# A change to a kernel

A Trainium2 kernel in Tile for eight cores. Each change is traced through the code before it is run; then its result is given, and at the end why.

## The inputs

From the reference program:

~~~python
kernel_name = 'mk_seq_postln_d1_jaxref_r4_9e5422'
~~~

The reference program's inputs, by name, type and shape, before any split over the cores:

~~~text
L0_attn_x: bfloat16 [4, 1024, 512]
L0_attn_Wq_sem: bfloat16 [512, 512]
L0_attn_Wk_sem: bfloat16 [512, 128]
L0_attn_Wq_geo: bfloat16 [512, 512]
L0_attn_Wk_geo: bfloat16 [512, 128]
L0_attn_Wv: bfloat16 [512, 256]
L0_attn_Wo: bfloat16 [1024, 512]
L0_attn_logit_scale: bfloat16 [16]
L0_ffn_SU_ug: bfloat16 [512]
L0_ffn_SU_dp: bfloat16 [2048]
L0_ffn_Wscale_ug: bfloat16 [4096]
L0_ffn_Wscale_dp: bfloat16 [512]
L0_ffn_W_up: bfloat16 [2048, 512]
L0_ffn_W_gate: bfloat16 [2048, 512]
L0_ffn_W_down: bfloat16 [512, 2048]
~~~

## The kernel

This version passes the check below.

~~~python
import numpy as np
import ml_dtypes
import concourse.bass as bass
import concourse.tile as tile
from concourse import mybir
from contextlib import ExitStack
F32 = mybir.dt.float32
BF = mybir.dt.bfloat16
ACT = mybir.ActivationFunctionType
ALU = mybir.AluOpType
AX = mybir.AxisListType
ALL8 = ("core_a", "core_b", "hbm")
NEG = -1.0e9
def input_shard_spec():
    return {
        "L0_attn_x": (("core_a", "core_b"), None, None),
        "L0_ffn_W_up": (ALL8, None),
        "L0_ffn_W_gate": (ALL8, None),
        "L0_ffn_W_down": (ALL8, None),
        "L0_ffn_Wscale_dp": (ALL8,),
    }
def _bf(a):
    return np.ascontiguousarray(np.asarray(a, np.float32).astype(ml_dtypes.bfloat16))
C_ID, C_H, C_HN, C_DS, C_M4, C_M8, C_M2, C_VM, C_END = 0, 128, 256, 384, 400, 404, 412, 414, 478
T_C, T_K, T_QR, T_M, T_LM, T_END = 0, 432, 560, 1584, 1632, 2144
def _tables():
    t = {}
    inv = 1.0 / 10000.0 ** (np.arange(0, 32, 2, dtype=np.float64) / 32)
    h1 = np.array([[1.0]])
    for _ in range(7):
        h1 = np.block([[h1, h1], [h1, -h1]])
    p = np.arange(128)
    c = np.zeros((128, C_END))
    c[:, C_ID : C_ID + 128] = np.eye(128)
    c[:, C_H : C_H + 128] = h1
    c[:, C_HN : C_HN + 128] = -h1
    c[p, C_DS + p % 16] = 1
    c[p, C_M4 + p // 32] = 1
    c[p, C_M8 + p // 16] = 1
    c[p, C_M2 + p // 64] = 1
    for j in range(8):
        c[p, C_VM + 8 * j + (2 * j + p // 64) % 8] = 1
    t["const"] = _bf(c)
    tri = np.where(p[None, :] <= p[:, None], 0.0, NEG)
    tb, ab = [], []
    for h in range(2):
        rem = [384 * h + 128 * j for j in range(3)] + [384 * (1 - h) + 128 * j for j in range(3)]
        loc = [768 + 128 * h, 768 + 128 * (1 - h)]
        m = np.zeros((128, T_END))
        cw = np.zeros((128, 6, 2, 33))
        for j, base in enumerate(rem):
            a = (base + p)[:, None] * inv[None, :]
            for b in range(2):
                sl = slice(64 * b, 64 * b + 64)
                cw[sl, j, b, 0:16] = np.cos(a[sl]) / 64
                cw[sl, j, b, 16:32] = np.sin(a[sl]) / 64
                cw[sl, j, b, 32] = 1 / 64
        m[:, 0:396] = cw.reshape(128, 396)
        m[:, 428] = 1 / 256
        k = []
        for base in loc:
            a = (base + p)[:, None] * inv[None, :]
            cc, ss = np.cos(a), np.sin(a)
            k.append(np.concatenate([cc, cc, -ss, ss], 1))
        m[:, T_K : T_K + 128] = np.stack(k, 1).reshape(128, 128)
        own = np.concatenate([384 * h + np.arange(384), loc[0] + p])
        ang = own[None, :] * inv[p % 16][:, None]
        m[:, T_QR : T_QR + 512] = np.cos(ang)
        m[:, T_QR + 512 : T_QR + 1024] = np.sin(ang)
        blk_end = np.concatenate([[s + 63, s + 127] for s in rem])
        a_ = np.ones((128, 4))
        b_ = np.zeros((128, 2))
        mk = np.zeros((128, 4, 12))
        for j, base in enumerate(rem[:3] + loc[:1]):
            pos = base + p
            mk[:, j] = np.where(blk_end[None, :] <= pos[:, None], 0.0, NEG)
            none = pos < 63
            a_[none, j] = 0.0
            if j == 0:
                b_[none] = [1 / 268.0, 256 / 268.0]
        m[:, T_M : T_M + 48] = mk.reshape(128, 48)
        m[:, T_LM : T_LM + 512] = np.concatenate([tri, np.full((128, 128), NEG if h == 0 else 0.0)] * 2, 1)
        tb.append(m)
        ab.append(np.concatenate([a_, b_], 1))
    t["tab"] = _bf(np.stack(tb))
    t["abtab"] = np.ascontiguousarray(np.stack(ab).astype(np.float32))
    return t
def kernel(tc, ins, outs):
    nc = tc.nc
    out = outs[0]
    tabs = {k: nc.inline_tensor(v, name="tb_" + k) for k, v in _tables().items()}
    V, S, G, PE, SY = nc.vector, nc.scalar, nc.gpsimd, nc.tensor, nc.sync
    pid = SY.partition_id()
    half = SY.snap(pid % 2)
    x_in = ins["L0_attn_x"]
    with ExitStack() as es:
        cst = es.enter_context(tc.sbuf_pool(name="cst", bufs=1))
        wk2 = es.enter_context(tc.sbuf_pool(name="wk2", bufs=2))
        ovp = es.enter_context(tc.sbuf_pool(name="ovp", bufs=1))
        psf = es.enter_context(tc.psum_pool(name="psf", bufs=5))
        psl = es.enter_context(tc.psum_pool(name="psl", bufs=3))
        def ps():
            return psf.tile([128, 512], F32, name="f")
        def pl_():
            return psl.tile([128, 512], F32, name="l")
        def pt():
            return ps()[:].bitcast(BF)
        def ptl():
            return pl_()[:].bitcast(BF)
        K = 1024
        OFF = dict(
            oall=0, wqs=0, qg=8 * K, ra=12 * K, rb=14 * K, wqG=16 * K, wT=20 * K, wkg=24 * K, wks=25 * K, wv=26 * K, z=28 * K,
            hB=32 * K, om=36 * K, bf0=32 * K, bf1=36 * K,
            hA=40 * K, wus=44 * K, wgs=46 * K, selS=48 * K, selG=49 * K, selA=50 * K,
        )
        def sb(shape, dt, name):
            if name in OFF:
                return ovp.tile(shape, dt, name=name, offset=OFF[name])
            return cst.tile(shape, dt, name=name)
        ET = mybir.EngineType
        es.enter_context(tc.manual_schedule(engines={ET.PE, ET.DVE, ET.Activation, ET.Pool}))
        const = sb([128, C_END], BF, "const")
        wus = sb([128, 2, 512], BF, "wus")
        wgs = sb([128, 2, 512], BF, "wgs")
        vec = sb([128, 16], BF, "vec")
        xa = sb([128, 8, 512], BF, "xa")
        xv = x_in[0]
        wkg = sb([128, 4, 128], BF, "wkg")
        wks = sb([128, 4, 128], BF, "wks")
        wv = sb([128, 4, 256], BF, "wv")
        tab = sb([128, T_END], BF, "tab")
        wqs = sb([128, 2, 4, 512], BF, "wqs")
        lsb = sb([128, 16], BF, "lsb")
        wds = sb([64, 16, 128], BF, "wds")
        abtab = sb([128, 6], F32, "abtab")
        wo = sb([128, 8, 512], BF, "wo")
        wsc = ins["L0_ffn_Wscale_ug"]
        def ldx(dst, start, n):
            SY.dma_start(out=dst, in_=xv[bass.ds(start, n * 128), :].rearrange("(j p) d -> p j d", p=128))
        def ldt(a, b):
            SY.dma_start(out=tab[:, a:b], in_=tabs["tab"][bass.ds(half, 1), :, a:b].rearrange("a p n -> p (a n)"))
        gpid = G.partition_id()
        ldx(xa[:, 3:4, :], half * 128 + 768, 1)
        S.dma_start(out=const[:], in_=tabs["const"][:, :])
        for nm, dst in (("L0_attn_Wk_geo", wkg), ("L0_attn_Wk_sem", wks), ("L0_attn_Wv", wv)):
            S.dma_start(out=dst[:], in_=ins[nm][:, :].rearrange("(p c) n -> p c n", c=4))
        ldx(xa[:, 7:8, :], half * (-128) + 896, 1)
        ldx(xa[:, 0:3, :], half * 384, 3)
        ldt(0, T_QR)
        ldx(xa[:, 4:7, :], half * (-384) + 384, 3)
        G.dma_start(out=lsb[:], in_=ins["L0_attn_logit_scale"][:].partition_broadcast(128))
        for u in range(2):
            G.dma_start(
                out=vec[:, 2 * u : 2 * u + 2], in_=wsc[bass.ds(gpid * 256 + 2048 * u, 256)].rearrange("(t p) -> p t", p=128)
            )
        G.dma_start(out=vec[:, 4:6], in_=ins["L0_ffn_SU_dp"][bass.ds(gpid * 256, 256)].rearrange("(t p) -> p t", p=128))
        G.dma_start(out=vec[:, 6:10], in_=ins["L0_ffn_SU_ug"][:].rearrange("(t p) -> p t", p=128))
        SY.dma_start(out=wqs[:, 1], in_=ins["L0_attn_Wq_geo"][:, :].rearrange("(p c) n -> p c n", c=4))
        ldt(T_QR, T_LM)
        SY.dma_start(out=wus[:], in_=ins["L0_ffn_W_up"][:, :].rearrange("(t p) n -> p t n", p=128))
        SY.dma_start(out=wgs[:], in_=ins["L0_ffn_W_gate"][:, :].rearrange("(t p) n -> p t n", p=128))
        SY.dma_start(out=wqs[:, 0], in_=ins["L0_attn_Wq_sem"][:, :].rearrange("(p c) n -> p c n", c=4))
        ldt(T_LM, T_END)
        SY.dma_start(out=wo[:], in_=ins["L0_attn_Wo"][:, :].rearrange("(c p) n -> p c n", p=128))
        SY.dma_start(out=wds[:].rearrange("p a n -> p (a n)"), in_=ins["L0_ffn_W_down"][:, :])
        G.dma_start(out=vec[0:64, 10:11], in_=ins["L0_ffn_Wscale_dp"][:].rearrange("(t p) -> p t", p=64))
        SY.dma_start(out=abtab[:], in_=tabs["abtab"][bass.ds(half, 1), :, :].rearrange("a p n -> p (a n)"))
        warm = sb([128, 1], F32, "warm")
        V.memset(warm[:], 0.0)
        S.activation(out=warm[:], in_=warm[:], func=ACT.Exp)
        wz = sb([128, 512], BF, "wz")
        V.memset(wz[:], 0.0)
        kT = sb([128, 4, 2, 256], BF, "kT")
        selA = sb([128, 4, 64], BF, "selA")
        selB = sb([128, 2, 8, 64], BF, "selB")
        V.memset(selA[:], 0.0)
        V.memset(selB[:], 0.0)
        V.memset(kT[:], 0.0)
        p = ps()
        for _ in range(11):
            PE.matmul(p[:], wz[:, 0:128], wz[:], start=True, stop=True)
        ident, hp, hn = (const[:, a : a + 128] for a in (C_ID, C_H, C_HN))
        hm4, hm8, hm2 = const[:, C_M4 : C_M4 + 4], const[:, C_M8 : C_M8 + 8], const[:, C_M2 : C_M2 + 2]
        wug = [sb([128, 8, 1024], BF, f"wug{s}") for s in range(2)]
        wd = sb([128, 8, 1024], BF, "wd")
        ces = ExitStack()
        cc = ces.enter_context(
            tc.collective(replica_groups=[list(range(8))], shared_outs=[wug[0][:], wug[1][:], wd[:]], sems=3)
        )
        selS = sb([128, 4, 4, 32], BF, "selS")
        idg = ident.rearrange("p (g d) -> p g d", g=4)
        G.tensor_copy(selS[:], idg.unsqueeze(2).to_broadcast([128, 4, 4, 32]))
        selG = sb([128, 2, 2, 2, 4, 16], BF, "selG")
        for ch in range(2):
            for s in range(2):
                src = idg[:, 2 * ch : 2 * ch + 2, 16 * s : 16 * s + 16]
                G.tensor_copy(selG[:, ch, s], src.unsqueeze(2).to_broadcast([128, 2, 4, 16]))
        G.tensor_copy(selA[:, :, 0:32], idg)
        for s in range(2):
            G.tensor_copy(selB[:, s, :, 32 + 16 * s : 48 + 16 * s], ident.rearrange("p (h d) -> p h d", h=8))
        lsc = sb([128, 16], F32, "lsc")
        S.activation(out=lsc[:], in_=lsb[:], func=ACT.Exp)
        V.tensor_scalar(out=lsc[:], in0=lsc[:], scalar1=float(1.0 / np.sqrt(32.0)), scalar2=None, op0=ALU.mult)
        def head_scale(mask, n, name):
            tmp = sb([128, 16 // n, n], F32, name + "t")
            V.tensor_tensor(
                out=tmp[:],
                in0=lsc[:].rearrange("p (a n) -> p a n", n=n),
                in1=mask.unsqueeze(1).to_broadcast([128, 16 // n, n]),
                op=ALU.mult,
            )
            r = sb([128, 16 // n], F32, name)
            V.tensor_reduce(out=r[:], in_=tmp[:], axis=AX.X, op=ALU.add)
            return r
        sc4, sc8 = head_scale(hm4, 4, "sc4"), head_scale(hm8, 8, "sc8")
        xT = sb([128, 4, 5, 128], BF, "xT")
        def xpose(slot, tl, eng):
            p = ptl() if slot > 2 else pt()
            for c in range(4):
                PE.transpose(p[:, 128 * c : 128 * c + 128], xa[:, tl, c::4], ident)
            src = p[:, 0:512].rearrange("p (c t) -> p c t", c=4)
            if eng is V:
                V.tensor_copy(xT[:, :, slot, :], src)
            else:
                S.copy(xT[:, :, slot, :], src)
        xpose(3, 3, V)
        xpose(4, 7, S)
        xpose(0, 0, V)
        xpose(1, 1, S)
        xpose(2, 2, V)
        wkx = sb([128, 4, 4, 2, 16], BF, "wkx")
        wkg5 = wkg[:].rearrange("p c (g s d) -> p c g s d", g=4, s=2)
        G.tensor_scalar(out=wkx[:, :, :, 0], in0=wkg5[:, :, :, 1], scalar1=-1.0, scalar2=None, op0=ALU.mult)
        G.tensor_copy(wkx[:, :, :, 1], wkg5[:, :, :, 0])
        knA = sb([128, 8, 2, 64], BF, "knA")
        vn = sb([128, 2, 256], BF, "vn")
        pk, pv_ = pl_(), pl_()
        for i, slot in enumerate((3, 4)):
            for c in range(4):
                PE.matmul(pk[:, 256 * i : 256 * i + 128], xT[:, c, slot, :], wkg[:, c], start=(c == 0), stop=(c == 3))
            for c in range(4):
                PE.matmul(pk[:, 256 * i + 128 : 256 * i + 256], xT[:, c, slot, :], wks[:, c], start=(c == 0), stop=(c == 3))
            for c in range(4):
                PE.matmul(pv_[:, 256 * i : 256 * i + 256], xT[:, c, slot, :], wv[:, c], start=(c == 0), stop=(c == 3))
        pk4 = pk[:].rearrange("p (i k g d) -> p i k g d", i=2, k=2, g=4)
        t1 = sb([128, 2, 4, 32], F32, "t1")
        t2 = sb([128, 2, 4, 32], F32, "t2")
        kt = tab[:, T_K : T_K + 128].rearrange("p (i k d) -> p i k d", i=2, k=2)
        for i in range(2):
            V.tensor_tensor(out=t1[:, i], in0=pk4[:, i, 0], in1=kt[:, i, 0].unsqueeze(1).to_broadcast([128, 4, 32]), op=ALU.mult)
            for s in range(2):
                V.tensor_tensor(
                    out=t2[:, i, :, 16 * s : 16 * s + 16],
                    in0=pk4[:, i, 0, :, 16 - 16 * s : 32 - 16 * s],
                    in1=kt[:, i, 1, 16 * s : 16 * s + 16].unsqueeze(1).to_broadcast([128, 4, 16]),
                    op=ALU.mult,
                )
            S.copy(
                knA[:, 4 * i : 4 * i + 4, :, 0:32],
                pk4[:, i, 1].unsqueeze(2).to_broadcast([128, 4, 2, 32]),
            )
        S.copy(vn[:].rearrange("p i n -> p (i n)"), pv_[:])
        V.tensor_tensor(
            out=knA[:, :, :, 32:64],
            in0=t1[:].rearrange("p i g d -> p (i g) d").unsqueeze(2).to_broadcast([128, 8, 2, 32]),
            in1=t2[:].rearrange("p i g d -> p (i g) d").unsqueeze(2).to_broadcast([128, 8, 2, 32]),
            op=ALU.add,
        )
        z = sb([128, 4, 432], BF, "z")
        for c in range(4):
            p = ps()
            for j in range(6):
                tl = j if j < 3 else j + 1
                PE.matmul(p[:, 66 * j : 66 * j + 66], xa[:, tl, c::4], tab[:, 66 * j : 66 * j + 66], start=True, stop=True)
            PE.matmul(p[:, 396:432], xa[:, 3, c::4], tab[:, 396:432], start=True, stop=False)
            PE.matmul(p[:, 396:432], xa[:, 7, c::4], tab[:, 396:432], start=False, stop=True)
            S.copy(z[:, c], p[:, 0:432])
        zb = z[:, :, 0:396].rearrange("p c (n k) -> p c n k", k=33)
        def zmean(c, n):
            return z[:, c, 32 : 32 + 33 * (n - 1) + 1 : 33]
        wqG = sb([128, 4, 2, 2, 8, 16], BF, "wqG")
        for ch in range(2):
            for s in range(2):
                V.tensor_copy(
                    wqG[:, :, ch, s],
                    wqs[:, 1, :, 256 * ch : 256 * ch + 256].rearrange("p c (h s d) -> p s c h d", h=8, s=2)[:, s],
                )
        p = ptl()
        for i in range(2):
            for g in range(4):
                PE.transpose(
                    p[:, g * 256 + i * 128 : g * 256 + i * 128 + 128],
                    knA[:, 4 * i + g].rearrange("p a b -> p (a b)"),
                    ident,
                )
        xo = xT[:, :, 0:4, :].rearrange("p c t n -> p c (t n)")
        qg = sb([128, 2, 2, 512], BF, "qg")
        qr = sb([128, 2, 2, 512], BF, "qr")
        ra = sb([128, 2, 512], BF, "ra")
        rb = sb([128, 2, 512], BF, "rb")
        cosb, sinb = tab[:, T_QR : T_QR + 512], tab[:, T_QR + 512 : T_QR + 1024]
        def q_geo(ch, s):
            p = ps()
            for c in range(4):
                PE.matmul(p[:], wqG[:, c, ch, s].rearrange("p h d -> p (h d)"), xo[:, c], start=(c == 0), stop=(c == 3))
            S.activation(out=qg[:, s, ch, :], in_=p[:], func=ACT.Copy, scale=sc8[:, ch : ch + 1])
        def rope(ch):
            G.tensor_tensor(out=qr[:, 0, ch], in0=qg[:, 0, ch], in1=cosb, op=ALU.mult)
            V.tensor_tensor(out=qr[:, 1, ch], in0=qg[:, 0, ch], in1=sinb, op=ALU.mult)
            V.tensor_tensor(out=rb[:, ch], in0=qg[:, 1, ch], in1=cosb, op=ALU.mult)
            V.tensor_tensor(out=ra[:, ch], in0=qg[:, 1, ch], in1=sinb, op=ALU.mult)
            V.tensor_tensor(out=qr[:, 1, ch], in0=qr[:, 1, ch], in1=rb[:, ch], op=ALU.add)
            V.tensor_tensor(out=qr[:, 0, ch], in0=qr[:, 0, ch], in1=ra[:, ch], op=ALU.subtract)
        for s in range(2):
            r = slice(64 * s, 64 * s + 64)
            V.tensor_copy(kT[r, :, s, :], p[r, :].rearrange("p (g n) -> p g n", g=4))
        wsu = sb([128, 2], F32, "wsu")
        V.tensor_tensor(out=wsu[:], in0=vec[:, 0:2], in1=vec[:, 4:6], op=ALU.mult)
        sug = sb([128, 4], F32, "sug")
        V.tensor_scalar(out=sug[:], in0=vec[:, 6:10], scalar1=float(512.0**-0.5), scalar2=None, op0=ALU.mult)
        diag = sb([128, 4, 128], BF, "diag")
        for t in range(2):
            V.tensor_scalar(out=diag[:, t], in0=ident, scalar1=wsu[:, t : t + 1], scalar2=None, op0=ALU.mult)
            V.tensor_scalar(out=diag[:, 2 + t], in0=ident, scalar1=vec[:, 2 + t : 3 + t], scalar2=None, op0=ALU.mult)
        q_geo(0, 0)
        pg = ps()
        pgv = pg[:, 0:192].rearrange("p (n f) -> p n f", f=16)
        for c in range(4):
            PE.matmul(pgv, wkg[:, c], zb[:, c, :, 0:16], start=(c == 0), stop=False)
        for c in range(4):
            PE.matmul(pgv, wkx[:, c].rearrange("p g s d -> p (g s d)"), zb[:, c, :, 16:32], start=False, stop=(c == 3))
        pm = ps()
        for c in range(4):
            PE.matmul(pm[:, 0:12], wks[:, c], zmean(c, 12), start=(c == 0), stop=(c == 3))
        for g in range(4):
            for c in range(4):
                for s in range(2):
                    PE.matmul(
                        pm[64 * s : 64 * s + 64, 16 + 16 * g : 16 + 16 * g + 13],
                        wv[:, c, 64 * g : 64 * g + 64],
                        zmean(c, 13),
                        start=False,
                        stop=(c == 3),
                        skip_group_check=True,
                    )
        gsel = sb([128, 12, 16], F32, "gsel")
        V.tensor_tensor(out=gsel[:], in0=pgv, in1=const[:, C_DS : C_DS + 16].unsqueeze(1).to_broadcast([128, 12, 16]), op=ALU.mult)
        kp = sb([128, 2, 12], BF, "kp")
        with nc.allow_low_precision(reason="bf16 keys"):
            V.tensor_reduce(out=kp[:, 1], in_=gsel[:], axis=AX.X, op=ALU.add)
        S.copy(kp[:, 0], pm[:, 0:12])
        q_geo(0, 1)
        pr = ps()
        for g in range(4):
            o = pr[:, 12 * g : 12 * g + 12]
            PE.matmul(o, selS[:, g].rearrange("p h d -> p (h d)"), kp[:, 0], start=True, stop=True)
        for ch in range(2):
            for s in range(2):
                o = pr[:, 48 + 12 * (2 * ch + s) : 60 + 12 * (2 * ch + s)]
                PE.matmul(o, selG[:, ch, s].rearrange("p g h d -> p (g h d)"), kp[:, 1], start=True, stop=True)
        kbS = sb([128, 4, 4, 12], BF, "kbS")
        kbG = sb([128, 4, 8, 12], BF, "kbG")
        for kb, off, mask, n in ((kbS, 0, hm4, 4), (kbG, 48, hm8, 8)):
            V.tensor_tensor(
                out=kb[:],
                in0=pr[:, off : off + 48].rearrange("p (a n) -> p a n", a=4).unsqueeze(2).to_broadcast([128, 4, n, 12]),
                in1=mask.unsqueeze(1).unsqueeze(3).to_broadcast([128, 4, n, 12]),
                op=ALU.mult,
            )
        rope(0)
        vbd = sb([128, 8, 8, 13], BF, "vbd")
        pvv = pm[:, 16:80].rearrange("p (g n) -> p g n", g=4)[:, :, 0:13]
        vm = const[:, C_VM : C_VM + 64].rearrange("p (j h) -> p j h", j=8)
        for jj in range(2):
            V.tensor_tensor(
                out=vbd[:].rearrange("p (g j) h n -> p j g h n", j=2)[:, jj],
                in0=pvv.unsqueeze(2).to_broadcast([128, 4, 8, 13]),
                in1=vm.rearrange("p (g j) h -> p j g h", j=2)[:, jj].unsqueeze(3).to_broadcast([128, 4, 8, 13]),
                op=ALU.mult,
            )
        q_geo(1, 0)
        q_geo(1, 1)
        rope(1)
        wT = sb([128, 4, 2, 2, 128], BF, "wT")
        for c in range(4):
            p = ps()
            for s in range(2):
                for u in range(2):
                    r = 2 * s + u
                    PE.matmul(
                        p[:, 128 * r : 128 * r + 128], (wgs if u else wus)[:, s, 128 * c : 128 * c + 128], diag[:, 2 * u + s], start=True, stop=True
                    )
            dst = wT[:, c].rearrange("p s u n -> p (s u n)")
            if c % 2:
                S.copy(dst, p[:])
            else:
                V.tensor_copy(dst, p[:])
        def had_mm(s, co2):
            p = ps()
            for k in range(2):
                co = 2 * co2 + k
                for ci in range(4):
                    hm = hn if bin(ci & co).count("1") % 2 else hp
                    PE.matmul(
                        p[:, 256 * k : 256 * k + 256],
                        hm,
                        wT[:, ci, s].rearrange("p u n -> p (u n)"),
                        start=(ci == 0),
                        stop=(ci == 3),
                    )
            return p
        wugm = [sb([128, 4, 256], BF, f"wugm{s}") for s in range(2)]
        def had_evac(s, co2, p, eng):
            for k in range(2):
                co = 2 * co2 + k
                src = p[:, 256 * k : 256 * k + 256]
                if eng[k] is S:
                    S.activation(out=wugm[s][:, co, :], in_=src, func=ACT.Copy, scale=sug[:, co : co + 1])
                else:
                    V.tensor_scalar(out=wugm[s][:, co, :], in0=src, scalar1=sug[:, co : co + 1], scalar2=None, op0=ALU.mult)
        def had_send(s):
            cc.remote_dma_broadcast_einops(
                wug[s][:], wugm[s][:].rearrange("p c n -> p (c n)"), remote_sem=cc.sems[s], repeat="R p f -> S p R f"
            )
        qS = sb([128, 4, 512], BF, "qS")
        for g in range(4):
            p = ps()
            for c in range(4):
                PE.matmul(p[:], wqs[:, 0, c, 128 * g : 128 * g + 128], xo[:, c], start=(c == 0), stop=(c == 3))
            S.activation(out=qS[:, g, :], in_=p[:], func=ACT.Copy, scale=sc4[:, g : g + 1])
        qL = sb([128, 8, 128], BF, "qL")
        def local_q(b):
            p = pl_()
            for jj in range(4):
                j = 4 * b + jj
                o = p[:, 128 * jj : 128 * jj + 128]
                a = 2 * (j % 2)
                PE.matmul(o, selA[:, a : a + 2].rearrange("p s k -> p (s k)"), qS[:, j // 2, 384:512], start=True, stop=False)
                a = 2 * (j % 4)
                for s in range(2):
                    PE.matmul(o, selB[:, s, a : a + 2].rearrange("p s k -> p (s k)"), qr[:, s, j // 4, 384:512], start=False, stop=(s == 1))
            S.copy(qL[:, 4 * b : 4 * b + 4].rearrange("p j n -> p (j n)"), p[:])
        def mexp(t):
            return tab[:, T_M + 12 * t : T_M + 12 * t + 12].unsqueeze(1).to_broadcast([128, 16, 12])
        x2 = sb([128, 4, 512], BF, "x2")
        x2T = sb([128, 4, 512], BF, "x2T")
        mhalf = sb([128, 1], F32, "mhalf")
        G.memset(mhalf[:], -0.5)
        def ln_stats(zz, sfx=""):
            st = wk2.tile([128, 6], F32, name="st" + sfx)
            V.bn_stats(st[:], zz)
            mv = wk2.tile([128, 2], F32, name="mv" + sfx)
            V.bn_aggr(mv[:], st[:])
            rs = wk2.tile([128, 1], F32, name="rs" + sfx)
            V.tensor_scalar(out=rs[:], in0=mv[:, 1:2], scalar1=1e-5, scalar2=None, op0=ALU.add)
            G.tensor_tensor(out=rs[:], in0=rs[:], in1=mhalf[:], op=ALU.pow)
            return mv, rs
        def ln_apply(dst, zz, mv, rs):
            V.tensor_scalar(out=dst, in0=zz, scalar1=mv[:, 0:1], scalar2=rs[:, 0:1], op0=ALU.subtract, op1=ALU.mult)
        def ln_apply_act(dst, zz, mv, rs):
            nb = wk2.tile([128, 1], F32, name="nb")
            V.scalar_tensor_tensor(out=nb[:], in0=mv[:, 0:1], scalar=-1.0, in1=rs[:], op0=ALU.mult, op1=ALU.mult)
            S.activation(out=dst, in_=zz, func=ACT.Identity, scale=rs[:, 0:1], bias=nb[:, 0:1])
        def x2_transpose(t, q, eng):
            for c in range(4):
                PE.transpose(q[:, 128 * c : 128 * c + 128], x2[:, t, 128 * c : 128 * c + 128], ident)
            src = q[:, 0:512].rearrange("p (c n) -> p c n", c=4)
            (eng.copy if eng is S else eng.tensor_copy)(x2T[:, :, 128 * t : 128 * t + 128], src)
        def pool_scores(o, t):
            r = slice(128 * t, 128 * t + 128)
            for g in range(4):
                PE.matmul(o[:, 48 * g : 48 * g + 48], qS[:, g, r], kbS[:, g].rearrange("p h n -> p (h n)"), start=(g == 0), stop=False, skip_group_check=True)
            for ch in range(2):
                for s in range(2):
                    PE.matmul(
                        o[:, 96 * ch : 96 * ch + 96],
                        qr[:, s, ch, r],
                        kbG[:, 2 * ch + s].rearrange("p h n -> p (h n)"),
                        start=False,
                        stop=False,
                        skip_group_check=True,
                    )
            PE.matmul(o.rearrange("p (h n) -> p h n", h=16), ident, mexp(t), start=False, stop=True, skip_group_check=True)
        smR = sb([128, 48, 12], F32, "smR")
        mxR = sb([128, 48], F32, "mxR")
        suR = sb([128, 48], F32, "suR")
        ppR = sb([128, 48, 13], BF, "ppR")
        G.memset(ppR[:, 16:48, 12:13], 0.0)
        pTR = sb([104, 6, 128], BF, "pTR")
        smL = sb([128, 16, 12], F32, "smL")
        nm = sb([128, 16], F32, "nm")
        lmask = tab[:, T_LM : T_LM + 512]
        pl = sb([128, 16, 256], BF, "pl")
        lsum = sb([128, 16], F32, "lsum")
        lp = {}
        def pair_mm(hg):
            p = lp[hg] = pl_()
            PE.matmul(p[:], qL[:, hg], kT[:, hg // 2].rearrange("p s n -> p (s n)"), start=True, stop=False)
            PE.matmul(p[:], ident, lmask, start=False, stop=True)
        def pair_max(hg):
            ml = wk2.tile([128, 2], F32, name="ml")
            V.tensor_reduce(out=ml[:], in_=lp[hg][:].rearrange("p (h n) -> p h n", h=2), axis=AX.X, op=ALU.max, negate=True)
            r = slice(2 * hg, 2 * hg + 2)
            V.tensor_tensor(out=nm[:, r], in0=nm[:, r], in1=ml[:], op=ALU.min)
        def pair_exp(hg):
            for s in range(2):
                h = 2 * hg + s
                S.activation(
                    out=pl[:, h, :], in_=lp[hg][:, 256 * s : 256 * s + 256], func=ACT.Exp, bias=nm[:, h : h + 1], accum_out=lsum[:, h : h + 1]
                )
        sdp = sb([64, 1], F32, "sdp")
        V.tensor_scalar(out=sdp[:], in0=vec[0:64, 10:11], scalar1=float(2048.0**-0.5), scalar2=None, op0=ALU.mult)
        ddp = sb([64, 64], BF, "ddp")
        V.tensor_scalar(out=ddp[:], in0=const[0:64, C_ID : C_ID + 64], scalar1=sdp[:, 0:1], scalar2=None, op0=ALU.mult)
        G.tensor_copy(ppR[:, 0:16, 12:13], abtab[:, 5:6].unsqueeze(1).to_broadcast([128, 16, 1]))
        ppL = sb([128, 16, 13], BF, "ppL")
        G.memset(ppL[:, :, 12:13], 0.0)
        hA = sb([128, 16, 384], BF, "hA")
        hB = sb([128, 16, 128], BF, "hB")
        order = [2 * r + s for s in range(2) for r in range(8)]
        def wsl(m, u, c):
            o = 256 * c + 128 * u
            return wug[m % 2][:, m // 2, o : o + 128]
        up = {}
        def up_mm(m):
            pgt, pu = up[m] = ps(), ps()
            for dstp, u in ((pgt, 1), (pu, 0)):
                for c in range(4):
                    PE.matmul(dstp[:, 0:384], wsl(m, u, c), x2T[:, c, 0:384], start=(c == 0), stop=(c == 3))
        def up_act(m):
            pgt, pu = up[m]
            sg = wk2.tile([128, 384], BF, name="sg")
            S.activation(out=sg[:], in_=pgt[:, 0:384], func=ACT.Silu)
            V.tensor_tensor(out=hA[:, m, :], in0=pu[:, 0:384], in1=sg[:], op=ALU.mult)
        sgt = {}
        def up_tanh_act(m):
            sg = sgt[m] = wk2.tile([128, 384], BF, name="sg")
            S.activation(out=sg[:], in_=up[m][0][:, 0:384], func=ACT.Tanh, scale=0.5)
        def up_tanh_dve(m):
            pgt, pu = up[m]
            sg = sgt[m]
            V.scalar_tensor_tensor(out=sg[:], in0=sg[:], scalar=1.0, in1=pgt[:, 0:384], op0=ALU.add, op1=ALU.mult)
            V.scalar_tensor_tensor(out=hA[:, m, :], in0=pu[:, 0:384], scalar=0.5, in1=sg[:], op0=ALU.mult, op1=ALU.mult)
        h0 = had_mm(0, 0)
        had_evac(0, 0, h0, (S, S))
        pA, pB = ps(), ps()
        pool_scores(pA[:, 0:192], 0)
        pool_scores(pA[:, 192:384], 1)
        pool_scores(pB[:, 0:192], 2)
        groups = ((pA, 0, 32), (pB, 32, 16))
        for p, a, n in groups:
            v = p[:, 0 : 12 * n].rearrange("p (h n) -> p h n", n=12)
            V.tensor_reduce(out=mxR[:, a : a + n], in_=v, axis=AX.X, op=ALU.max)
            V.tensor_tensor(out=smR[:, a : a + n], in0=v, in1=mxR[:, a : a + n].unsqueeze(2).to_broadcast([128, n, 12]), op=ALU.subtract)
            S.activation(out=smR[:, a : a + n], in_=smR[:, a : a + n], func=ACT.Exp)
        h0 = had_mm(0, 1)
        had_evac(0, 1, h0, (S, S))
        had_send(0)
        vwo = sb([104, 2, 512], BF, "vwo")
        for a in range(2):
            p = ps()
            for j in range(4):
                PE.matmul(p[0:104, :], vbd[:, 4 * a + j].rearrange("p h n -> p (h n)"), wo[:, 4 * a + j, :], start=(j == 0), stop=(j == 3))
            S.copy(vwo[:, a, :], p[0:104, :])
        qt = pt()
        pos = [ps(), ps(), ps()]
        PE.matmul(pos[0][:], ident, xa[:, 0, :], start=True, stop=False)
        for gi, (_, a, n) in enumerate(groups):
            r = slice(a, a + n)
            k0, k1 = a // 8, (a + n) // 8
            V.tensor_reduce(out=suR[:, r], in_=smR[:, r], axis=AX.X, op=ALU.add)
            V.reciprocal(suR[:, r], suR[:, r])
            V.tensor_tensor(out=ppR[:, r, 0:12], in0=smR[:, r], in1=suR[:, r].unsqueeze(2).to_broadcast([128, n, 12]), op=ALU.mult)
            if a == 0:
                V.tensor_scalar(
                    out=ppR[:, 0:16, 0:12], in0=ppR[:, 0:16, 0:12], scalar1=abtab[:, 0:1], scalar2=abtab[:, 4:5], op0=ALU.mult, op1=ALU.add
                )
            for k in range(k0, k1):
                PE.transpose(qt[0:104, 128 * k : 128 * k + 128], ppR[:, 8 * k : 8 * k + 8].rearrange("p h n -> p (h n)"), ident)
            (V.tensor_copy if gi else S.copy)(pTR[:, k0:k1].rearrange("p a n -> p (a n)"), qt[0:104, 128 * k0 : 128 * k1])
            if gi == 0:
                PE.matmul(pos[1][:], ident, xa[:, 1, :], start=True, stop=False)
                PE.matmul(pos[2][:], ident, xa[:, 2, :], start=True, stop=False)
        for t in range(3):
            for a in range(2):
                PE.matmul(pos[t][:], pTR[:, 2 * t + a, :], vwo[:, a, :], start=False, stop=(a == 1))
        local_q(0)
        ms = [ln_stats(pos[0][:], "0"), ln_stats(pos[1][:], "1")]
        ln_apply_act(x2[:, 0, :], pos[0][:], *ms[0])
        local_q(1)
        pL = pl_()
        pool_scores(pL[:, 0:192], 3)
        vL = pL[:, 0:192].rearrange("p (h n) -> p h n", n=12)
        pair_mm(0)
        ms.append(ln_stats(pos[2][:], "2"))
        ln_apply_act(x2[:, 1, :], pos[1][:], *ms[1])
        x2_transpose(0, pt(), S)
        V.tensor_reduce(out=nm[:], in_=vL, axis=AX.X, op=ALU.max, negate=True)
        ln_apply(x2[:, 2, :], pos[2][:], *ms[2])
        x2_transpose(1, pt(), S)
        S.copy(smL[:], vL)
        x2_transpose(2, pt(), V)
        pair_mm(1)
        pair_max(0)
        pair_exp(0)
        pair_mm(2)
        cc.wait_inc(cc.sems[0], 16, acquire=[wug[0][:]])
        h1 = {}
        def hadamard_1(i):
            h1[0] = had_mm(1, i)
            had_evac(1, i, h1[0], (S, S))
            if i:
                had_send(1)
        aT = sb([128, 8, 128], BF, "aT")
        wdT = sb([128, 16, 64], BF, "wdT")
        bf0 = sb([128, 16, 64], F32, "bf0")
        bf1 = sb([128, 16, 64], F32, "bf1")
        wdm = sb([128, 16, 64], BF, "wdm")
        def wd_transpose(a):
            p = pl_()
            for m in range(8):
                PE.matmul(p[:, 64 * m : 64 * m + 64], wds[:, 8 * a + m, :], ddp[:], start=True, stop=True)
            S.copy(wdT[:, 8 * a : 8 * a + 8, :].rearrange("p a n -> p (a n)"), p[:])
        def wd_hadamard(a):
            p = pl_()
            PE.matmul(p[:], hp, wdT[:, 8 * a : 8 * a + 8, :].rearrange("p a n -> p (a n)"), start=True, stop=True)
            S.copy(bf0[:, 8 * a : 8 * a + 8, :].rearrange("p a n -> p (a n)"), p[:])
        def wd_butterflies():
            cur, nxt = bf0, bf1
            for st in (1, 2, 4, 8):
                dst = wdm if st == 8 else nxt
                iv = cur[:].rearrange("p (b two s) n -> p b two (s n)", two=2, s=st)
                ov = dst[:].rearrange("p (b two s) n -> p b two (s n)", two=2, s=st)
                G.tensor_tensor(out=ov[:, :, 0], in0=iv[:, :, 0], in1=iv[:, :, 1], op=ALU.add)
                G.tensor_tensor(out=ov[:, :, 1], in0=iv[:, :, 0], in1=iv[:, :, 1], op=ALU.subtract)
                cur, nxt = dst, cur
            cc.remote_dma_broadcast_einops(
                wd[:], wdm[:].rearrange("p c n -> p (c n)"), remote_sem=cc.sems[2], repeat="R p f -> S p R f"
            )
        side = {
            0: lambda: hadamard_1(0),
            1: lambda: hadamard_1(1),
            2: lambda: wd_transpose(0),
            3: lambda: wd_transpose(1),
            4: lambda: wd_hadamard(0),
            5: lambda: (wd_hadamard(1), wd_butterflies()),
        }
        for k in range(7):
            j = k + 1
            if k:
                up_tanh_act(order[k - 1])
            pair_max(j)
            if k:
                up_tanh_dve(order[k - 1])
            pair_exp(j)
            up_mm(order[k])
            if k in side:
                side[k]()
            if k < 5:
                pair_mm(k + 3)
        up_tanh_act(order[6])
        up_tanh_dve(order[6])
        exL = sb([128, 16, 12], F32, "exL")
        V.tensor_tensor(out=smL[:], in0=smL[:], in1=nm[:].unsqueeze(2).to_broadcast([128, 16, 12]), op=ALU.add)
        S.activation(out=exL[:], in_=smL[:], func=ACT.Exp)
        su = sb([128, 16], F32, "su")
        V.tensor_reduce(out=su[:], in_=exL[:], axis=AX.X, op=ALU.add)
        V.tensor_tensor(out=su[:], in0=su[:], in1=lsum[:], op=ALU.add)
        ri = sb([128, 16], F32, "ri")
        V.reciprocal(ri[:], su[:])
        V.tensor_tensor(out=ppL[:, :, 0:12], in0=exL[:], in1=ri[:].unsqueeze(2).to_broadcast([128, 16, 12]), op=ALU.mult)
        def norm(g):
            for h in range(4 * g, 4 * g + 4):
                V.tensor_scalar(out=pl[:, h, :], in0=pl[:, h, :], scalar1=ri[:, h : h + 1], scalar2=None, op0=ALU.mult)
        plTs = {}
        def ptrans(g):
            q = ptl()
            qv = q[:].rearrange("p (h i n) -> p h i n", h=4, i=2)
            for h in range(4):
                for i in range(2):
                    PE.transpose(qv[:, h, i], pl[:, 4 * g + h, 128 * i : 128 * i + 128], ident)
            plTs[g] = plT = wk2.tile([128, 4, 2, 128], BF, name="plT")
            (S.copy if g % 2 else V.tensor_copy)(plT[:].rearrange("p h i n -> p (h i n)"), q[:])
        def pvmul(g):
            pa = pl_()
            for s in range(2):
                for i in range(2):
                    PE.matmul(
                        pa[64 * s : 64 * s + 64, 0:256],
                        vn[:, i, 64 * g : 64 * g + 64],
                        plTs[g][:].rearrange("p (a s) i n -> p s i a n", s=2)[:, s, i],
                        start=(i == 0),
                        stop=(i == 1),
                    )
            (V.tensor_copy if g % 2 else S.copy)(aT[:, 2 * g : 2 * g + 2, :].rearrange("p a n -> p (a n)"), pa[:, 0:256])
        pTL = sb([104, 2, 128], BF, "pTL")
        loc = {}
        def ppl_trans():
            q = ptl()
            for a in range(2):
                PE.transpose(q[0:104, 128 * a : 128 * a + 128], ppL[:, 8 * a : 8 * a + 8].rearrange("p h n -> p (h n)"), ident)
            V.tensor_copy(pTL[:].rearrange("p a n -> p (a n)"), q[0:104, 0:256])
        def out_proj():
            p = loc["p"] = pl_()
            PE.matmul(p[:], ident, xa[:, 3, :], start=True, stop=False)
            for a in range(2):
                PE.matmul(p[:], pTL[:, a, :], vwo[:, a, :], start=False, stop=False)
            for j in range(8):
                PE.matmul(p[:], aT[:, j, :], wo[:, j, :], start=False, stop=(j == 7))
        def local_ln():
            mv, rs = ln_stats(loc["p"][:], "3")
            ln_apply(x2[:, 3, :], loc["p"][:], mv, rs)
        steps = {
            7: (lambda: norm(0),),
            8: (lambda: norm(1),),
            9: (lambda: ptrans(0), lambda: norm(2)),
            10: (lambda: pvmul(0), lambda: ptrans(1), lambda: norm(3)),
            11: (lambda: pvmul(1), lambda: ptrans(2)),
            12: (lambda: pvmul(2), lambda: ptrans(3)),
            13: (lambda: pvmul(3), ppl_trans),
            14: (out_proj, local_ln),
        }
        for k in range(7, 16):
            if k == 8:
                cc.wait_inc(cc.sems[1], 16, acquire=[wug[1][:]])
            up_mm(order[k])
            for f in steps.get(k, ()):
                f()
            up_act(order[k])
        x2_transpose(3, ptl(), V)
        cc.wait_inc(cc.sems[2], 16, acquire=[wd[:]])
        ces.close()
        om = sb([128, 4, 512], BF, "om")
        oall = sb([128, 4, 8, 512], BF, "oall")
        c2 = es.enter_context(
            tc.collective(replica_groups=[list(range(8))], shared_outs=[oall[:, t] for t in range(4)], sems=4)
        )
        def up_b():
            for b in range(4):
                pgt, pu = ps(), ps()
                ms = order[4 * b : 4 * b + 4]
                for dstp, u in ((pgt, 1), (pu, 0)):
                    for k, m in enumerate(ms):
                        for c in range(4):
                            PE.matmul(dstp[:, 128 * k : 128 * k + 128], wsl(m, u, c), x2T[:, c, 384:512], start=(c == 0), stop=(c == 3))
                sg = wk2.tile([128, 512], BF, name="sgB")
                S.activation(out=sg[:], in_=pgt[:], func=ACT.Silu)
                V.tensor_tensor(
                    out=hB[:, ms[0] : ms[0] + 7 : 2, :],
                    in0=pu[:].rearrange("p (k n) -> p k n", k=4),
                    in1=sg[:].rearrange("p (k n) -> p k n", k=4),
                    op=ALU.mult,
                )
        def down(t):
            p = pl_()
            if t == 3:
                PE.matmul(p[:], ident, x2[:, t, :], start=True, stop=False)
            for k, m in enumerate(order):
                lh = hA[:, m, 128 * t : 128 * t + 128] if t < 3 else hB[:, m, :]
                PE.matmul(
                    p[:].rearrange("p (r o) -> p r o", r=8),
                    lh,
                    wd[:, :, 64 * m : 64 * m + 64],
                    start=(k == 0 and t < 3),
                    stop=(k == 15),
                )
            if t < 3:
                zz = wk2.tile([128, 512], F32, name="zz")
                V.tensor_tensor(out=zz[:], in0=p[:], in1=x2[:, t, :], op=ALU.add)
                src = zz
            else:
                src = p
            mv, rs = ln_stats(src[:], "o")
            ln_apply(om[:, t, :], src[:], mv, rs)
            c2.remote_dma_broadcast_einops(oall[:, t], om[:, t, :], remote_sem=c2.sems[t], repeat="R p f -> S p R f")
            c2.wait_inc(c2.sems[t], 16, acquire=[oall[:, t]])
            ov = out[:, :, :]
            for h in range(2):
                base = 384 * h + 128 * t if t < 3 else 768 + 128 * h
                src = oall[:, t].rearrange("p (b h) d -> p h b d", h=2)[:, h]
                SY.dma_start(out=ov[:, base : base + 128, :].rearrange("b p d -> p b d"), in_=src)
        down(0)
        down(1)
        down(2)
        up_b()
        down(3)
~~~

## The check

Each version is built for the chip and then run in the instruction-level simulator with its race detector on. The run must end, and the outputs must be finite and agree with the reference within bounds. A version can fail by a data race, a semaphore race, a deadlock, NaN or inf, wrong values, a read of memory that it has not written, or a refusal by the build. The simulator fills memory that was never written with NaN and refuses most reads of bytes that still belong to an earlier tile. Tile gives a tile its slot at its first write; tiles of one tag take their slots in the order in which the code first writes them, while other ready work may be reordered; a deadlock over slots is found when the kernel is built.

## Change 1, to the kernel above

~~~diff
--- before.py
+++ after.py
@@ -110,7 +110,7 @@
         K = 1024
         OFF = dict(
             oall=0, wqs=0, qg=8 * K, ra=12 * K, rb=14 * K, wqG=16 * K, wT=20 * K, wkg=24 * K, wks=25 * K, wv=26 * K, z=28 * K,
-            hB=32 * K, om=36 * K, bf0=32 * K, bf1=36 * K,
+            hB=32 * K, om=36 * K, hb0=32 * K, hb1=36 * K, bf0=32 * K, bf1=36 * K,
             hA=40 * K, wus=44 * K, wgs=46 * K, selS=48 * K, selG=49 * K, selA=50 * K,
         )
         def sb(shape, dt, name):
@@ -146,6 +146,7 @@
             S.dma_start(out=dst[:], in_=ins[nm][:, :].rearrange("(p c) n -> p c n", c=4))
         ldx(xa[:, 7:8, :], half * (-128) + 896, 1)
         ldx(xa[:, 0:3, :], half * 384, 3)
+        SY.dma_start(out=wqs[:, 0], in_=ins["L0_attn_Wq_sem"][:, :].rearrange("(p c) n -> p c n", c=4))
         ldt(0, T_QR)
         ldx(xa[:, 4:7, :], half * (-384) + 384, 3)
         G.dma_start(out=lsb[:], in_=ins["L0_attn_logit_scale"][:].partition_broadcast(128))
@@ -159,7 +160,6 @@
         ldt(T_QR, T_LM)
         SY.dma_start(out=wus[:], in_=ins["L0_ffn_W_up"][:, :].rearrange("(t p) n -> p t n", p=128))
         SY.dma_start(out=wgs[:], in_=ins["L0_ffn_W_gate"][:, :].rearrange("(t p) n -> p t n", p=128))
-        SY.dma_start(out=wqs[:, 0], in_=ins["L0_attn_Wq_sem"][:, :].rearrange("(p c) n -> p c n", c=4))
         ldt(T_LM, T_END)
         SY.dma_start(out=wo[:], in_=ins["L0_attn_Wo"][:, :].rearrange("(c p) n -> p c n", p=128))
         SY.dma_start(out=wds[:].rearrange("p a n -> p (a n)"), in_=ins["L0_ffn_W_down"][:, :])
@@ -266,6 +266,13 @@
             in1=t2[:].rearrange("p i g d -> p (i g) d").unsqueeze(2).to_broadcast([128, 8, 2, 32]),
             op=ALU.add,
         )
+        xo = xT[:, :, 0:4, :].rearrange("p c t n -> p c (t n)")
+        qS = sb([128, 4, 512], BF, "qS")
+        for g in range(4):
+            p = ps()
+            for c in range(4):
+                PE.matmul(p[:], wqs[:, 0, c, 128 * g : 128 * g + 128], xo[:, c], start=(c == 0), stop=(c == 3))
+            S.activation(out=qS[:, g, :], in_=p[:], func=ACT.Copy, scale=sc4[:, g : g + 1])
         z = sb([128, 4, 432], BF, "z")
         for c in range(4):
             p = ps()
@@ -293,7 +300,6 @@
                     knA[:, 4 * i + g].rearrange("p a b -> p (a b)"),
                     ident,
                 )
-        xo = xT[:, :, 0:4, :].rearrange("p c t n -> p c (t n)")
         qg = sb([128, 2, 2, 512], BF, "qg")
         qr = sb([128, 2, 2, 512], BF, "qr")
         ra = sb([128, 2, 512], BF, "ra")
@@ -391,10 +397,7 @@
                         p[:, 128 * r : 128 * r + 128], (wgs if u else wus)[:, s, 128 * c : 128 * c + 128], diag[:, 2 * u + s], start=True, stop=True
                     )
             dst = wT[:, c].rearrange("p s u n -> p (s u n)")
-            if c % 2:
-                S.copy(dst, p[:])
-            else:
-                V.tensor_copy(dst, p[:])
+            S.copy(dst, p[:])
         def had_mm(s, co2):
             p = ps()
             for k in range(2):
@@ -422,12 +425,6 @@
             cc.remote_dma_broadcast_einops(
                 wug[s][:], wugm[s][:].rearrange("p c n -> p (c n)"), remote_sem=cc.sems[s], repeat="R p f -> S p R f"
             )
-        qS = sb([128, 4, 512], BF, "qS")
-        for g in range(4):
-            p = ps()
-            for c in range(4):
-                PE.matmul(p[:], wqs[:, 0, c, 128 * g : 128 * g + 128], xo[:, c], start=(c == 0), stop=(c == 3))
-            S.activation(out=qS[:, g, :], in_=p[:], func=ACT.Copy, scale=sc4[:, g : g + 1])
         qL = sb([128, 8, 128], BF, "qL")
         def local_q(b):
             p = pl_()
@@ -481,6 +478,11 @@
                         skip_group_check=True,
                     )
             PE.matmul(o.rearrange("p (h n) -> p h n", h=16), ident, mexp(t), start=False, stop=True, skip_group_check=True)
+        def butterfly(cur, dst, st):
+            iv = cur[:].rearrange("p (b two s) n -> p b two (s n)", two=2, s=st)
+            ov = dst[:].rearrange("p (b two s) n -> p b two (s n)", two=2, s=st)
+            G.tensor_tensor(out=ov[:, :, 0], in0=iv[:, :, 0], in1=iv[:, :, 1], op=ALU.add)
+            G.tensor_tensor(out=ov[:, :, 1], in0=iv[:, :, 0], in1=iv[:, :, 1], op=ALU.subtract)
         smR = sb([128, 48, 12], F32, "smR")
         mxR = sb([128, 48], F32, "mxR")
         suR = sb([128, 48], F32, "suR")
@@ -592,6 +594,13 @@
         pool_scores(pL[:, 0:192], 3)
         vL = pL[:, 0:192].rearrange("p (h n) -> p h n", n=12)
         pair_mm(0)
+        hb0 = sb([128, 4, 256], F32, "hb0")
+        hb1 = sb([128, 4, 256], F32, "hb1")
+        ph = [pl_(), pl_()]
+        for ci in range(4):
+            PE.matmul(
+                ph[ci // 2][:, 256 * (ci % 2) : 256 * (ci % 2) + 256], hp, wT[:, ci, 1].rearrange("p u n -> p (u n)"), start=True, stop=True
+            )
         ms.append(ln_stats(pos[2][:], "2"))
         ln_apply_act(x2[:, 1, :], pos[1][:], *ms[1])
         x2_transpose(0, pt(), S)
@@ -600,17 +609,15 @@
         x2_transpose(1, pt(), S)
         S.copy(smL[:], vL)
         x2_transpose(2, pt(), V)
-        pair_mm(1)
         pair_max(0)
         pair_exp(0)
+        for a in range(2):
+            S.copy(hb0[:, 2 * a : 2 * a + 2, :].rearrange("p a n -> p (a n)"), ph[a][:])
+        butterfly(hb0, hb1, 1)
+        butterfly(hb1, hb0, 2)
+        pair_mm(1)
         pair_mm(2)
         cc.wait_inc(cc.sems[0], 16, acquire=[wug[0][:]])
-        h1 = {}
-        def hadamard_1(i):
-            h1[0] = had_mm(1, i)
-            had_evac(1, i, h1[0], (S, S))
-            if i:
-                had_send(1)
         aT = sb([128, 8, 128], BF, "aT")
         wdT = sb([128, 16, 64], BF, "wdT")
         bf0 = sb([128, 16, 64], F32, "bf0")
@@ -626,22 +633,21 @@
             PE.matmul(p[:], hp, wdT[:, 8 * a : 8 * a + 8, :].rearrange("p a n -> p (a n)"), start=True, stop=True)
             S.copy(bf0[:, 8 * a : 8 * a + 8, :].rearrange("p a n -> p (a n)"), p[:])
         def wd_butterflies():
-            cur, nxt = bf0, bf1
-            for st in (1, 2, 4, 8):
-                dst = wdm if st == 8 else nxt
-                iv = cur[:].rearrange("p (b two s) n -> p b two (s n)", two=2, s=st)
-                ov = dst[:].rearrange("p (b two s) n -> p b two (s n)", two=2, s=st)
-                G.tensor_tensor(out=ov[:, :, 0], in0=iv[:, :, 0], in1=iv[:, :, 1], op=ALU.add)
-                G.tensor_tensor(out=ov[:, :, 1], in0=iv[:, :, 0], in1=iv[:, :, 1], op=ALU.subtract)
-                cur, nxt = dst, cur
+            butterfly(bf0, bf1, 1)
+            butterfly(bf1, bf0, 2)
+            butterfly(bf0, bf1, 4)
+            butterfly(bf1, wdm, 8)
             cc.remote_dma_broadcast_einops(
                 wd[:], wdm[:].rearrange("p c n -> p (c n)"), remote_sem=cc.sems[2], repeat="R p f -> S p R f"
             )
+        def wug1_send():
+            for co in range(4):
+                S.activation(out=wugm[1][:, co, :], in_=hb0[:, co, :], func=ACT.Copy, scale=sug[:, co : co + 1])
+            had_send(1)
         side = {
-            0: lambda: hadamard_1(0),
-            1: lambda: hadamard_1(1),
-            2: lambda: wd_transpose(0),
-            3: lambda: wd_transpose(1),
+            1: lambda: wd_transpose(0),
+            2: lambda: wd_transpose(1),
+            3: wug1_send,
             4: lambda: wd_hadamard(0),
             5: lambda: (wd_hadamard(1), wd_butterflies()),
         }
@@ -718,7 +724,7 @@
             11: (lambda: pvmul(1), lambda: ptrans(2)),
             12: (lambda: pvmul(2), lambda: ptrans(3)),
             13: (lambda: pvmul(3), ppl_trans),
-            14: (out_proj, local_ln),
+            14: (out_proj,),
         }
         for k in range(7, 16):
             if k == 8:
@@ -727,7 +733,7 @@
             for f in steps.get(k, ()):
                 f()
             up_act(order[k])
-        x2_transpose(3, ptl(), V)
+        local_ln()
         cc.wait_inc(cc.sems[2], 16, acquire=[wd[:]])
         ces.close()
         om = sb([128, 4, 512], BF, "om")
@@ -751,27 +757,7 @@
                     in1=sg[:].rearrange("p (k n) -> p k n", k=4),
                     op=ALU.mult,
                 )
-        def down(t):
-            p = pl_()
-            if t == 3:
-                PE.matmul(p[:], ident, x2[:, t, :], start=True, stop=False)
-            for k, m in enumerate(order):
-                lh = hA[:, m, 128 * t : 128 * t + 128] if t < 3 else hB[:, m, :]
-                PE.matmul(
-                    p[:].rearrange("p (r o) -> p r o", r=8),
-                    lh,
-                    wd[:, :, 64 * m : 64 * m + 64],
-                    start=(k == 0 and t < 3),
-                    stop=(k == 15),
-                )
-            if t < 3:
-                zz = wk2.tile([128, 512], F32, name="zz")
-                V.tensor_tensor(out=zz[:], in0=p[:], in1=x2[:, t, :], op=ALU.add)
-                src = zz
-            else:
-                src = p
-            mv, rs = ln_stats(src[:], "o")
-            ln_apply(om[:, t, :], src[:], mv, rs)
+        def send(t):
             c2.remote_dma_broadcast_einops(oall[:, t], om[:, t, :], remote_sem=c2.sems[t], repeat="R p f -> S p R f")
             c2.wait_inc(c2.sems[t], 16, acquire=[oall[:, t]])
             ov = out[:, :, :]
@@ -779,8 +765,48 @@
                 base = 384 * h + 128 * t if t < 3 else 768 + 128 * h
                 src = oall[:, t].rearrange("p (b h) d -> p h b d", h=2)[:, h]
                 SY.dma_start(out=ov[:, base : base + 128, :].rearrange("b p d -> p b d"), in_=src)
+        def down(t):
+            p = pl_()
+            for k, m in enumerate(order):
+                PE.matmul(
+                    p[:].rearrange("p (r o) -> p r o", r=8),
+                    hA[:, m, 128 * t : 128 * t + 128],
+                    wd[:, :, 64 * m : 64 * m + 64],
+                    start=(k == 0),
+                    stop=(k == 15),
+                )
+            zz = wk2.tile([128, 512], F32, name="zz")
+            V.tensor_tensor(out=zz[:], in0=p[:], in1=x2[:, t, :], op=ALU.add)
+            mv, rs = ln_stats(zz[:], "o")
+            ln_apply(om[:, t, :], zz[:], mv, rs)
+            send(t)
+        def down_last():
+            st = sb([128, 2, 6], F32, "stL")
+            hs = []
+            for f in range(2):
+                p = pl_()
+                hs.append(p)
+                PE.matmul(p[:, 0:256], ident, x2[:, 3, 256 * f : 256 * f + 256], start=True, stop=False)
+                for k, m in enumerate(order):
+                    PE.matmul(
+                        p[:, 0:256].rearrange("p (r o) -> p r o", r=4),
+                        hB[:, m, :],
+                        wd[:, 4 * f : 4 * f + 4, 64 * m : 64 * m + 64],
+                        start=False,
+                        stop=(k == 15),
+                    )
+                V.bn_stats(st[:, f], p[:, 0:256])
+            mv = sb([128, 2], F32, "mvL")
+            V.bn_aggr(mv[:], st[:])
+            rs = sb([128, 1], F32, "rsL")
+            V.tensor_scalar(out=rs[:], in0=mv[:, 1:2], scalar1=1e-5, scalar2=None, op0=ALU.add)
+            G.tensor_tensor(out=rs[:], in0=rs[:], in1=mhalf[:], op=ALU.pow)
+            ln_apply_act(om[:, 3, 256:512], hs[1][:, 0:256], mv, rs)
+            ln_apply(om[:, 3, 0:256], hs[0][:, 0:256], mv, rs)
+            send(3)
         down(0)
+        x2_transpose(3, pt(), V)
         down(1)
         down(2)
         up_b()
-        down(3)
+        down_last()
~~~

### Trace

1. Hunks in order.
 - `OFF`: new `hb0=32*K`, `hb1=36*K`, on the bytes of `bf0`/`hB` and `bf1`/`om`.
 - `wqs[:, 0]` load: moved up the SY queue.
 - `xo` and the `qS` loop: moved before `z` (PSUM tag `f`, reads `sc4`).
 - `wT` evacuation: all on ScalarE.
 - `butterfly`: new GpSimd helper.
 - `hb0`, `hb1` and `ph = [pl_(), pl_()]`: placed after `pair_mm(0)` (PSUM tag `l`, 3 buffers); four matmuls fill `ph`.
 - `pair_mm(1)`: moved below `pair_exp(0)`, the `hb0` copies and two butterflies.
 - `hadamard_1`: replaced by `wug1_send` at side 3; `wd_transpose` moves to sides 1 and 2.
 - `local_ln`: moved after the loop; `x2_transpose(3, ...)` moved between `down(0)` and `down(1)`, now on tag `f`.
 - Tail: `down` split into `down` and `down_last` with two half-width PSUM tiles; `send` factored out.

2. Moved `qS`. It reads `wqs[:, 0]` (DMA, earlier in the code), `xo` (a view of `xT`, slots 0 to 3, all written by `xpose`), and `sc4`, made by `head_scale` before `xpose`. Each `f` tile is drained by its own `S.activation` in the same trip. Every name is written before its read, and the outer `p` is set again by `p = ptl()` before `kT` uses it. No fault.

3. Bytes at 32K and 36K. `hb0` is 4·256·4 = 4096 bytes per partition, so 32K to 36K; `hb1` takes 36K to 40K. `z` ends at 28K + 4·432·2 = 28K + 3456, below 32K, and `hA` starts at 40K. Does `bf0` land on `hb0` while it is being read? `wug1_send` reads `hb0` at side 3; the first write of `bf0` is `wd_hadamard(0)` at side 4, later on the same ScalarE order, and Tile tracks releases. `bf1` follows `butterfly(hb0, hb1, 1)` and `butterfly(hb1, hb0, 2)` on GpSimd. Closed.

4. Arithmetic of the split Hadamard. Old: output `co` is the sum over `ci` of ±H·wT with sign from `ci & co`. New: H·wT[ci], then butterflies of stride 1 and 2 over four blocks, which is the same 4-point Hadamard transform. The scale `sug[:, co]` is still applied in `wug1_send`. The values agree.

5. Tag `l` around the new `ph`, in code order. `local_q(0)` takes buffer 0, `local_q(1)` buffer 1, `pL = pl_()` buffer 2, `pair_mm(0)` buffer 0 after `qL`'s first copy, `ph[0]` buffer 1 after the second copy. `ph[1]` is next. Which buffer is free? The live tiles are then:
 - `pL`: last read by `S.copy(smL[:], vL)`, below.
 - `lp[0]`: last read by `pair_exp(0)`, further below.
 - `ph[0]`: read by `S.copy(hb0...)`, below that.
 That is three live tiles for three buffers, so the matmuls of ci = 2, 3 into `ph[1]` must await one of these releases. The earliest possible is `pL`'s.

6. Can `S.copy(smL[:], vL)` run before the `ph[1]` matmuls? The kernel enters `tc.manual_schedule(engines={ET.PE, ET.DVE, ET.Activation, ET.Pool})`, so the order on these engines is taken to be that of the code. ScalarE's code order is:
 - `ln_apply_act(x2[:, 1, :], ...)`
 - the `S.copy` inside `x2_transpose(0, pt(), S)`
 - the `S.copy` inside `x2_transpose(1, pt(), S)`
 - `S.copy(smL[:], vL)`
 - `pair_exp(0)`
 - the `hb0` copies.
 The copy of `x2_transpose(0)` reads the PSUM written by `PE.transpose(q[:, 128 * c ...], x2[:, t, ...], ident)`. Those transposes stand in the code after the four `ph` matmuls, on the TensorE.

7. The cycle: TensorE holds the ci = 2 matmul until `pL` is released; `pL` waits for `S.copy(smL)`; ScalarE is held at the `x2T` copy of `x2_transpose(0)`; that copy needs the transposes queued behind the ci = 2 matmul. VectorE does not help: its `V.tensor_reduce(out=nm[:], in_=vL, ...)` can proceed, but `pL` still has its ScalarE reader. Does hardware reordering open it? The Trainium skill's TensorE page says matmuls stay in program order and only weight loads are pulled ahead, and ScalarE is strict FIFO.

8. Does another buffer assignment avoid it? If slots are picked freely rather than in rotation, the count is unchanged: `pL`, `lp[0]` and `ph[0]` occupy all three. Releasing `lp[0]` needs `pair_exp(0)`, and releasing `ph[0]` needs the `hb0` copy, both on ScalarE behind the same blocked copy. Every choice is blocked.

9. Why the earlier version does not meet this: after `pair_mm(0)` it had no other `l` tile until `pair_mm(1)`, which stands after `S.copy(smL[:], vL)` and needs only the buffer of `local_q(1)`. `pair_mm(2)` followed, taking `pL`'s buffer after its readers. So at most `pL`, `lp[0]` and one more were live, and the transposes were ahead on TensorE. The change adds a fourth live tile above those transposes. Only a scheduler free to move the transposes ahead of `ph[1]` would escape; the printed manual order points against it.

10. Remaining places. In the loop, `lp` pairs with side tiles: at k = 1, after `pair_exp(2)`, `lp[3]` and the `wd_transpose(0)` tile are live, then `pair_mm(4)`; that fits in three. At k = 3, `wug1_send` uses no PSUM. Its send precedes `cc.wait_inc(cc.sems[1], 16, ...)` at k = 8, so that semaphore still has its producer.

11. Tail. `x2_transpose(3, pt(), V)` precedes `up_b`, which reads columns 384:512 of `x2T`. `down_last` uses two `l` tiles, each with its own start matmul into columns 0:256; the halves of `wd` take 4·64 = 256 columns each. `bn_stats` over two equal halves aggregates correctly, and `mhalf` on GpSimd touches only SBUF. No fault.

12. Weighing: one fault, a slot cycle on tag `l` between TensorE and ScalarE at `ph[1]`, certain under in-order engines and met before any output. The build should report it, or the run should stop there. Forecast: deadlock.

Verdict before the run: it deadlocks (chance of passing: 6 in 100).

### Result

The version deadlocked.

~~~text
concourse.bass_interp.DeadlockException: Deadlock detected!
Tile l_686 (needed by I-689, InstMatmult from kernel.py::601) is waiting for a slot of tag 'l' (without tag= or offset=, a tile's tag is its name) of pool 'psl' (bufs=3); all of that tag's slots are held by l_670, l_680, l_685.
If the tiles on a line above must be live at the same time, raise bufs= for their tag or give some of them another tag.
Core 0, ins I-690, InstMatmult from kernel.py::601 deadlocked waiting for instruction I-689, InstMatmult from kernel.py::601 to start in instruction I-690
Core 0, ins I-702, InstMatmult from kernel.py::463 deadlocked waiting for instruction I-690, InstMatmult from kernel.py::601 to start in instruction I-702
Core 0, ins I-703, InstMatmult from kernel.py::463 deadlocked waiting for instruction I-702, InstMatmult from kernel.py::463 to start in instruction I-703
Core 0, ins I-704, InstMatmult from kernel.py::463 deadlocked waiting for instruction I-702, InstMatmult from kernel.py::463 to start in instruction I-704
Core 0, ins I-706, InstTensorCopy from kernel.py::465 deadlocked waiting for instruction I-705, InstMatmult from kernel.py::463 to complete in instruction I-706
Core 0, ins I-706, InstTensorCopy from kernel.py::465 deadlocked waiting for instruction I-702, InstMatmult from kernels/t
~~~

## Trying a fix

Steps 5 to 7 found this fault. `l_686`, wanted by I-689 at line 601, is `ph[1]`; the holders `l_670`, `l_680`, `l_685` are likely `pL`, `lp[0]`, `ph[0]`. I-702 at line 463 is a transpose queued behind I-690. The message is cut. The `ph` matmuls must follow those transposes.

~~~diff
--- before.py
+++ after.py
@@ -597,9 +597,4 @@
         hb0 = sb([128, 4, 256], F32, "hb0")
         hb1 = sb([128, 4, 256], F32, "hb1")
-        ph = [pl_(), pl_()]
-        for ci in range(4):
-            PE.matmul(
-                ph[ci // 2][:, 256 * (ci % 2) : 256 * (ci % 2) + 256], hp, wT[:, ci, 1].rearrange("p u n -> p (u n)"), start=True, stop=True
-            )
         ms.append(ln_stats(pos[2][:], "2"))
         ln_apply_act(x2[:, 1, :], pos[1][:], *ms[1])
@@ -610,4 +605,9 @@
         S.copy(smL[:], vL)
         x2_transpose(2, pt(), V)
+        ph = [pl_(), pl_()]
+        for ci in range(4):
+            PE.matmul(
+                ph[ci // 2][:, 256 * (ci % 2) : 256 * (ci % 2) + 256], hp, wT[:, ci, 1].rearrange("p u n -> p (u n)"), start=True, stop=True
+            )
         pair_max(0)
         pair_exp(0)
~~~

All transposes now precede the `ph` matmuls, so ScalarE can reach `S.copy(smL[:], vL)` and free `pL` for `ph[1]`. `pair_exp(0)` then frees a slot for `pair_mm(1)`, and the first `hb0` copy frees one for `pair_mm(2)`; three buffers suffice. No space is added. The remaining risk is a second fault hidden in the loop, the shared bytes at 32K or the new tail, none of which shows a cycle in the code. Chance of passing: 88 in 100.

The patched version passed the check.

The run confirms that moving the `ph` loop cures the deadlock with three `l` slots; the patched version was not run on a chip. The patch gives up the loop's place before the transposes. "All transposes" is too wide: `x2_transpose(3, pt(), V)` still follows. Nor must the loop follow `x2_transpose(2, pt(), V)`: by the code, just after `S.copy(smL[:], vL)` would also do, which no run tested. "Must follow those transposes" is too strong as well: by the code, moving `S.copy(smL[:], vL)` above `x2_transpose(0, pt(), S)` would free `pL` with the loop left where it was; no run tested that either.

## Why change 1 failed

The deciding rule is in the code and the stated slot rule: `bufs=3` on `psl`, a slot taken at first write, and an engine order fixed by `tc.manual_schedule`. A wait for a slot therefore also holds what its engine has queued behind it. Before the change, the next `l` tile after `pair_mm(0)` came after the transposes and `S.copy(smL[:], vL)`, which protected these lines.

On a chip. The build stops while the instructions are being ordered, so no program exists and nothing reaches a chip.

The trace in hindsight. The forecast was right, with the right cause; steps 5 to 8 decided it and hold. Recounted: four `l` tiles against three slots; `hb0` is 4·256·4 = 4096 bytes; each half in `down_last` is 4·64 = 256 columns.

Step 6 took `tc.manual_schedule` to mean code order, and step 9 left a free scheduler open; the message shows that TensorE kept the order. The "Only" of step 9 is wrong: a scheduler free to move `S.copy(smL[:], vL)` ahead of the blocked `x2T` copy on ScalarE would also have freed `pL`. Of step 12's two places, the build is the one where it stopped. The patched version passed with the rest of the change in place, which supports the steps that cleared it.

To carry over. When a change adds or moves tiles of a shared tag in a manually scheduled kernel, count the live tiles at each first write. For a tile beyond `bufs`, check that some holder can be released: none of its remaining accesses may wait, through data or engine order, on that write or on work queued behind it.
